# A change to a kernel

A Trainium2 kernel in raw Bass. Each change is traced through the code before it is run; then its result is given, and at the end why.

## The inputs

From the reference program:

~~~python
kernel_name = 'mk_recurrent_d2_jaxref_r4_41cfc6'
~~~

The reference program's inputs, by name, type and shape:

~~~text
L0_attn_x: float32 [4, 1024, 256]
L0_attn_qkv_w: float32 [256, 768]
L0_attn_qkv_b: float32 [768]
L0_attn_proj_w: float32 [256, 256]
L0_attn_proj_b: float32 [256]
L0_attn_rel_bias: float32 [127, 16]
L0_ffn_w_router: float32 [256, 32]
L0_ffn_w_gate: float32 [32, 256, 256]
L0_ffn_w_up: float32 [32, 256, 256]
L0_ffn_w_down: float32 [32, 256, 256]
L1_attn_Wq: float32 [256, 256]
L1_attn_bq: float32 [256]
L1_attn_Wk: float32 [256, 256]
L1_attn_bk: float32 [256]
L1_attn_Wv: float32 [256, 256]
L1_attn_bv: float32 [256]
L1_ffn_Wg: float32 [256, 8]
L1_ffn_bg: float32 [8]
L1_ffn_W1: float32 [8, 256, 1024]
L1_ffn_b1: float32 [8, 1024]
L1_ffn_W2: float32 [8, 1024, 256]
L1_ffn_b2: float32 [8, 256]
~~~

## The kernel

This version passes the check below. Parts that the changes do not touch are left out, as marked.

~~~python
import numpy as np
import concourse.bass as bass
from concourse import mybir
F32 = mybir.dt.float32
I32 = mybir.dt.int32
ALU = mybir.AluOpType
ACT = mybir.ActivationFunctionType
AX = mybir.AxisListType
P = 128
BATCH, SEQ, D = 4, 1024, 256
T = BATCH * SEQ
NT = T // P
KD = D // P
LN_EPS = 1e-5
HEADS, WIN = 16, 64
HD = D // HEADS
PAIRS = HEADS // 2
E0, F0 = 32, 256
CAP = -(-5 * T // (4 * E0))
SLOTS0 = E0 * CAP
E1, F1, TOPK = 8, 1024, 2
PAIR_SLOTS, SINGLE_SLOTS = T * TOPK // (2 * P), E1 - 1
SLOT_TILES = [2] * PAIR_SLOTS + [1] * SINGLE_SLOTS
SLOT_AT = [sum(SLOT_TILES[:n]) for n in range(len(SLOT_TILES))]
NSLOT = len(SLOT_TILES)
TILES1 = sum(SLOT_TILES)
SLOTS1 = TILES1 * P
SPARE_ROWS = (PAIR_SLOTS - 1) * 2 * P - (PAIR_SLOTS * 2 + SINGLE_SLOTS) * P
assert (T * TOPK + E1 * (P - 1)) // P <= TILES1
KF1, WEXP = F1 // P, KD * F1 + F1 // P * D + F1 // P + D
UNIT_EPS, TOPK_EPS = 1e-8, 1e-8
HALF = D // 2 + 1
CONST_COLS = {}
def constants():
    p = np.arange(P)
    parts = [
# ... lines 37 to 42 left out
        ("iota0", np.tile(np.arange(E0), (P, 1))),
        ("iota0_low", np.tile(np.arange(E0) - E0, (P, 1))),
        ("iota1_low", np.tile(np.arange(E1) - E1, (P, 1))),
        ("result_row", (np.arange(TOPK * NT) * P)[None, :] + p[:, None] + 1),
        ("row_no", np.tile(np.arange(P), (P, 1))),
        ("slot_start", np.tile(np.array(SLOT_AT) * P, (P, 1))),
    ]
    at = 0
# ... lines 51 to 57 left out
    dft = np.concatenate([np.cos(ang), -np.sin(ang), alt[:, None]], 1)
    dft[:, P] = 0.0
    w = np.where(f == 0, 1.0, 2.0)[:, None] / D
    inv = np.concatenate([(w * np.cos(ang.T))[:, 0:HALF], (-w * np.sin(ang.T))[:, 1:HALF - 1],
                          np.tile(alt[0:HALF] / D, (P, 1))], 1)
    return const, dft.astype(np.float32), inv.astype(np.float32)
CONSTS = constants()
class Waits:
    def __init__(self, engine):
        self.engine, self.seen = engine, {}
    def wait_ge(self, sem, value):
        if self.seen.get(sem, 0) < value:
            self.engine.wait_ge(sem, value)
            self.seen[sem] = value
class Count:
    def __init__(self):
        self.n = 0
    def step(self):
        self.n += 1
        return 1
class Use:
    def __init__(self, bank, before, filled, emptied):
        self.bank, self.before, self.filled, self.emptied = bank, before, filled, emptied
class Banks:
    def __init__(self):
        self.fills, self.frees, self.use = [0] * 8, [0] * 8, {}
    def take(self, item, bank, frees=1):
        before = self.frees[bank]
        self.fills[bank] += 1
        self.frees[bank] += frees
        self.use[item] = Use(bank, before, self.fills[bank], self.frees[bank])
GT = 4 * CAP // P
GROUP = 4
UNITS, UW, UT, SR, PR0, STEPS = NT // 2, 4, 2 * P, 2, 5, 2 * NT
QUADS, RR = PAIRS // 2, 4
QUARTERS = NT // 4
EARLY_STEPS, FIRST_EXPERT_STEP, LAST_EXPERT_STEP = 10, 11, 62
PUT_TILES, GOT = 4, 4
EXPERT_PIECES = GT + 2 * E0
class Order:
    def __init__(self, banks):
        self.banks, self.plan, self.clock, self.late = banks, [], 0, []
        self.last, self.turn = {}, 0
    def settle(self, until):
        while self.late and self.late[0][0] <= until:
            self.plan.append(self.late.pop(0)[2])
    def need(self, item):
        for due, _, pending in list(self.late):
            if pending == item:
                self.settle(due)
    def add(self, what, *at):
        self.settle(self.clock)
        self.plan.append((what, *at))
    def later(self, columns, item):
        self.late.append((self.clock + columns, len(self.plan) + len(self.late), item))
        self.late.sort()
    def spare(self):
        self.turn += 1
        return SPARE[self.turn % len(SPARE)]
    def take(self, item, bank):
        for read in self.last.pop(bank, ()):
            self.need(read)
        self.banks.take(item, bank)
    def product(self, what, *at, bank=None, columns, frees=1, then):
        bank = self.spare() if bank is None else bank
        for item in self.last.get(bank, ()):
            self.need(item)
        self.add(what, *at)
        self.banks.take((what, *at), bank, frees)
        self.clock += columns
        self.last[bank] = [(name, *at) for name, _ in then]
        for name, lag in then:
            self.later(lag, (name, *at))
SPARE = (2, 3, 6, 7)
def schedule0(banks):
    order = Order(banks)
    add, need = order.add, order.need
    def q(unit):
        order.product("q", unit, columns=8 * UT, then=[("q_out", 100)])
    def k(unit):
        order.product("k", unit, columns=8 * UT, frees=2, then=[("k_out", 100)])
    def v(unit):
        order.product("v", unit, columns=8 * UT, frees=2, then=[("v_out", 100)])
    def score(s):
        need(("q_out", s // UW))
        need(("k_out", s // UW))
        order.product("score", s, bank=s % 2, columns=4 * UT, then=[("score_out", 100), ("exp", 3700), ("share", 4600)])
    def pturn(s):
        need(("share", s))
        order.product("pturn", s, columns=4 * P, then=[("pt_out", 100)])
    def pv(t):
        need(("pt_out", 2 * t + 1))
        need(("v_out", t // 2))
        order.product("pv", t, columns=8 * P, then=[("even", 100), ("odd", 700)])
    def proj(t):
        need(("odd", t))
        order.product("proj", t, columns=4 * D, then=[("s_out", 100)])
    def rows(n):
        order.product("rows", n, columns=2 * P, then=[("rows_out", 100)])
    def gu(ex):
        need(("rows_out", GT * (ex // GROUP) + GT - 1))
        order.product("gu", ex, bank=4, columns=16 * CAP, then=[("tanh", 100), ("gate", 800)])
    def down(ex):
        need(("gate", ex))
        order.product("down", ex, columns=8 * D, frees=2, then=[("y_out", 100)])
    def turn(layer, g, tiles=8):
        for t in range(g, g + tiles, 2):
            order.take(("turn", layer, t // 2), (4, 5)[(t // 2) % 2])
        add("turn", layer, g)
    def logits0(g):
        order.product("logits0", g, columns=0, then=[("logits0_out", 0)])
    def fold():
        for n in range(3):
            for c in range(KD):
                order.take(("wf", n, c), c)
        order.take(("bf",), 2)
        order.take(("vp",), 3)
        add("fold")
    def route0_count():
        for i in range(2):
            order.take(("before0", i), 4 + i)
            order.take(("total0", i), 6 + i)
        add("route0_count")
    def route1(g):
        order.product("route1", g, columns=0, then=[("route1_out", 0)])
    def start():
        add("stats", 0, 0)
        add("stats", 0, 8)
        add("norm", 0, 0)
        turn(0, 0)
        add("q_bias")
        add("stats", 0, 16)
        add("norm", 0, 8)
        q(0)
        k(0)
        v(0)
        turn(0, 8)
        add("stats", 0, 24)
        add("norm", 0, 16)
        logits0(0)
        logits0(8)
        turn(0, 16)
        add("norm", 0, 24)
        logits0(16)
        turn(0, 24)
        logits0(24)
        for g in range(0, NT, 8):
            need(("logits0_out", g))
        add("route0_best")
        fold()
    def routing():
        add("route0_hot")
        yield
        route0_count()
        yield
        add("route0_running")
        yield
        add("route0_put")
        add("route0_rows", 0)
        yield
        add("route0_get")
        yield
        for t in range(PUT_TILES, NT, PUT_TILES):
            add("route0_rows", t)
            yield
            if t == 2 * PUT_TILES:
                add("route0_gate")
            yield
    def experts():
        add("load0_first")
        for n in range(GT):
            rows(n)
            yield
        for ex in range(E0):
            grp, j = divmod(ex, GROUP)
            gu(ex)
            if ex + 2 < E0:
                add("load_gu", ex + 2)
            if grp + 1 < E0 // GROUP:
                for t in ((0,), (1,), (2,), (3, 4))[j]:
                    rows((grp + 1) * GT + t)
            yield
            if ex:
                down(ex - 1)
                if 1 < ex + 1 < E0:
                    add("load_down", ex + 1)
            yield
        down(E0 - 1)
# ... lines 246 to 263 left out
    def advance(generator):
        return next(generator, generator) is generator
    route, ffn, pieces = routing(), experts(), [0]
    def side(half):
        if advance(route):
            wanted = (half - 2 * FIRST_EXPERT_STEP + 1) * EXPERT_PIECES // (2 * (LAST_EXPERT_STEP - FIRST_EXPERT_STEP))
            while pieces[0] < min(wanted, EXPERT_PIECES + 1):
                advance(ffn)
                pieces[0] += 1
    start()
    score(0)
    score(1)
    for s in range(STEPS + 4):
        u, g = divmod(s, UW)
        if s + 2 < STEPS:
# ... lines 279 to 294 left out
CH = 2 * P
CHUNKS, PER_BATCH = T // CH, SEQ // CH
QQ, KK, VV = 0, 1, 2
HR, FIRST_H_BANK = 3, 2
WR = 3
XR = 3
YR = 6
ROWS_AT_ONCE = 8
ROW_GROUPS = [(k, t) for t in range(0, NT, ROWS_AT_ONCE) for k in range(TOPK)]
XS_AT = CHUNKS + 3
def schedule1(banks):
    plan, turns = [], {"spectra": 0}
    def add(what, *at):
        item = (what, *at)
        plan.append(item)
        if what == "spectra":
            for n in (KK, VV, QQ):
                turns["spectra"] += 1
                banks.take(("spectra", at[0], n), turns["spectra"] % 2)
        elif what == "nyq_count":
            banks.take(("nyq_upto",), 2)
            banks.take(("nyq_total",), 3)
        elif what == "route1_count":
            banks.take(("before1",), 4)
            banks.take(("total1",), 5)
        elif what in ("rows_of", "inverse"):
            banks.take(item, 7)
        elif what == "xg_turn":
            banks.take(item, 6)
        elif what == "w1":
            if at[0] == 0:
                for c in range(HR):
                    banks.take((*item, c), FIRST_H_BANK + c)
        elif what == "w2":
            banks.take(item, 5)
# ... lines 330 to 374 left out
def build(nc, a, out):
    top, SBUF_END = [16512], 229344
    def place(name, shape, dtype=F32):
        size = 4
        for n in shape[1:]:
            size *= n
        t = nc.alloc_sbuf_tensor_at(name, list(shape), dtype, offset=top[0])
        top[0] += -(-size // 32) * 32
        assert top[0] <= SBUF_END, (name, top[0])
        return t
    def dram(name, shape):
        return nc.dram_tensor(name, shape, F32, kind="Internal").ap()
    signal = nc.alloc_semaphore
    PS = nc.alloc_psum_tensor("PS", [P, 8, 512], F32)
# ... lines 389 to 391 left out
    use = banks.use
    full = [signal(f"bank{b}_full") for b in range(8)]
    free = [signal(f"bank{b}_free") for b in range(8)]
# ... lines 395 to 405 left out
    C = {n: const[:, lo:hi] for n, (lo, hi) in CONST_COLS.items()}
# ... lines 407 to 415 left out
    stats = place("stats", [P, NT, 6])
    mean_var = place("mean_var", [P, NT, 2])
    rstd = place("rstd", [P, NT])
    NB = D + 1
    RN = E1 + 3
    router1 = place("router1", [P, KD, RN])
    router1_out = place("router1_out", [P, NT, RN])
    router1_b = place("router1_b", [P, E1])
    bn = place("bn", [P, 3, KD])
    bf = place("bf", [P, 3, 2])
    nyq_b = place("nyq_b", [P, 3])
    persistent_top = top[0]
    X = place("X", [P, NT, D])
    xn_base = top[0]
    XN = place("XN", [P, NT, D])
    after_xn = top[0]
    XT0 = place("XT0", [P, NT // 2, KD, 2 * P])
    top[0] = after_xn
    S = place("S", [P, NT, D])
    late_base = top[0]
    XT1 = place("XT1", [P, NT // 2, KD, 2 * P])
    work = top[0]
    top[0] = SBUF_END - 12 * D
    zeros = place("zeros", [P, D])
    top[0] = work
    router0 = place("router0", [P, KD, E0])
    qkv_w = place("qkv_w", [P, KD, 3 * D])
    qkv_w_top = top[0]
    proj_w = place("proj_w", [P, KD, D])
    qkv_b = place("qkv_b", [P, 3 * KD])
    q_bias = place("q_bias", [P, 2, KD])
# ... lines 447 to 453 left out
    top[0] = late_base
# ... lines 455 to 457 left out
    totals0 = place("totals0", [P, E0, NT])
    running0 = place("running0", [P, E0, NT])
    reset0 = place("reset0", [P, E0, NT])
    assert top[0] <= work
    top[0] = l0_work
    q2_base = top[0]
    Q2 = place("Q2", [P, 2, KD, UW, 2, WIN])
    KB = place("KB", [P, KD, UW, 4, WIN])
    after_kb = top[0]
    VB = place("VB", [P, 2, UW, QUADS, 2, 2 * HD])
    sc = place("sc", [P, SR, KD, 4, WIN])
    sc_max = place("sc_max", [P, SR, KD * 4])
    prob_base = top[0]
    prob = place("prob", [P, PR0, PAIRS, WIN])
    PT = place("PT", [P, 2, 2, QUADS, P])
    after_pt = top[0]
    row_sum = place("row_sum", [P, RR, PAIRS])
    OT = place("OT", [P, 2, KD, P])
    y0 = place("y0", [P, 2, 2, D])
    top[0] = late_base
    rows0 = place("rows0", [P, 2, D])
    rowsT = place("rowsT", [P, 2, KD, GROUP * CAP])
    wgt0 = place("wgt0", [P, 2, 3, KD, F0])
    silu0 = place("silu0", [P, 2, KD, CAP])
    hT0 = place("hT0", [P, 2, KD, CAP])
    assert top[0] <= work
    top[0] = prob_base
    dft = place("dft", [P, KD, NB])
    Wn = place("Wn", [P, 3, KD, D])
    WF0 = place("WF0", [P, 3, KD, NB])
    b_rep = place("b_rep", [P, KD, P])
    v_rep = place("v_rep", [P, KD, P])
    assert top[0] <= after_pt
    top[0] = q2_base
    got0 = place("got0", [P, GOT, 4, D])
    assert top[0] <= after_kb
    top[0] = prob_base
    mix_tanh = place("mix_tanh", [P, 2, 4, D])
    assert top[0] <= after_pt
    top[0] = after_xn
# ... lines 498 to 530 left out
    top[0] = work
    Wf = place("Wf", [P, 3, KD, NB])
    assert top[0] <= qkv_w_top
    top[0] = qkv_w_top
# ... lines 535 to 540 left out
    Z = place("Z", [P, 3, 3, 2, CH])
    SQ = place("SQ", [P, 2, 3, 2, CH])
    MAG = place("MAG", [P, 3, 3, CH])
    PR = place("PR", [P, 2, 4, CH])
    RUN = place("RUN", [P, 2, 2, CH])
    U = place("U", [P, 2, 2, CH])
    s1 = place("s1", [P, 2, 2, D])
    KF = KF1
    top[0] = persistent_top
    WE = place("WE", [P, WR, WEXP])
# ... lines 551 to 555 left out
    top[0] = persistent_top + -(-4 * WR * WEXP // 32) * 32
# ... lines 557 to 559 left out
    top[0] = after_xn
# ... lines 561 to 563 left out
    top[0] = late_base
    xs = [place(f"xs{q}", [P, 2, 4, D]) for q in range(QUARTERS // 2)]
    assert top[0] <= work
    top[0] = work
    xs += [place(f"xs{q}", [P, 2, 4, D]) for q in range(QUARTERS // 2, QUARTERS)]
    top[0] = persistent_top
# ... lines 570 to 574 left out
    filled = signal("pool_filled")
    router0_in, qkv_w_in, attn_in = signal("router0_in"), signal("qkv_w_in"), signal("attn_in")
    router1_in, dft_in = signal("router1_in"), signal("dft_in")
    wn_in = [signal(f"wn{n}_in") for n in range(3)]
# ... lines 579 to 585 left out
    sc_max_done, sc_sub_done = signal("sc_max_done"), signal("sc_sub_done")
    row_sum_done, inv_sum_done, prob_ready = signal("row_sum_done"), signal("inv_sum_done"), signal("prob_ready")
    even_heads, v_rep_done = signal("even_heads"), signal("v_rep_done")
    bf_part = signal("bf_part")
    b_rep_done, bf_done, rn_done, wf_saved = signal("b_rep_done"), signal("bf_done"), signal("rn_done"), signal("wf_saved")
    rows_in = [signal(f"rows0_{i}_in") for i in range(2)]
    gu_in = [signal(f"gate_up{i}_in") for i in range(2)]
    dn_in = [signal(f"down{i}_in") for i in range(2)]
# ... lines 594 to 600 left out
    def wait_layer0_end(w):
        u = use["proj", NT - 1]
        w.wait_ge(free[u.bank], u.emptied)
        for i in range(2):
            w.wait_ge(y0_out[i], 16 * E0)
# ... lines 606 to 624 left out
    def wait_x_free(w):
        w.wait_ge(x1_saved, 16 * QUARTERS)
        w.wait_ge(xn_saved, 16 * QUARTERS)
        last = use["turn", 1, NT // 2 - 1]
        w.wait_ge(full[last.bank], last.filled)
    def wait_rows_known(w):
        w.wait_ge(rows_ready, 2)
        w.wait_ge(weight1_ready, TOPK)
    def wait_attn1_end(w):
        for i in range(2):
            w.wait_ge(s1_saved[i], 16 * (CHUNKS // 2))
        w.wait_ge(ran, 2 * CHUNKS)
        w.wait_ge(summed, 2 * CHUNKS)
    def wait_experts_read(w):
        for n in (NSLOT - 2, NSLOT - 1):
            u = use["w2", n]
            w.wait_ge(full[u.bank], u.filled)
    def v_of(PS, u, win, g):
        rows = PS[64 * win:64 * win + 64, u.bank, :]
        return rows.rearrange("p (j i g n) -> p j i g n", j=2, i=QUADS, g=2)[:, :, :, g, :]
    def tensor(e):
        w = Waits(e)
        def fill_from(u):
            w.wait_ge(free[u.bank], u.before)
        def emptied(item):
            w.wait_ge(free[use[item].bank], use[item].emptied)
        def turn(layer, g):
            w.wait_ge(const_in, 16)
            for pair in range(g // 2, g // 2 + (2 if layer else 4)):
                u = use["turn", layer, pair]
                fill_from(u)
                out_v = PS[:, u.bank, :].rearrange("p (k n) -> p k n", k=KD)
                for k in range(KD):
                    for j in range(2):
                        w.wait_ge(ln_xn, NT * layer + 2 * pair + j + 1)
                        m = e.transpose(out_v[:, k, j * P:(j + 1) * P], XN[:, 2 * pair + j, k * P:(k + 1) * P], ident)
                m.then_inc(full[u.bank], 1)
        def fold():
            for n in range(3):
                w.wait_ge(wn_in[n], 16)
                w.wait_ge(dft_in, 48)
                for c in range(KD):
                    u = use["wf", n, c]
                    fill_from(u)
                    for k in range(KD):
                        m = e.matmul(PS[:, c, 0:NB], Wn[:, n, k, c * P:(c + 1) * P], dft[:, k, :], start=k == 0,
                                     stop=k == KD - 1)
                    m.then_inc(full[c], 1)
                fill_from(use["bf",])
                for part in range(2):
                    for k in range(KD):
                        m = e.matmul(PS[:, 2, 2 * n + part:2 * n + part + 1], dft[:, k, part * P:(part + 1) * P],
                                     bn[:, n, k:k + 1], start=k == 0, stop=k == KD - 1)
                m.then_inc(bf_part, 1)
                w.wait_ge(b_rep_done, n + 1)
                for k in range(KD):
                    m = e.matmul(PS[:, 2, 8 + n:9 + n], b_rep[:, k, :], dft[:, k, D:NB], start=k == 0, stop=k == KD - 1)
            m.then_inc(full[2], 1)
            u = use["vp",]
            w.wait_ge(attn_in, 64)
            w.wait_ge(v_rep_done, 1)
            fill_from(u)
            for c in range(KD):
                m = e.matmul(PS[:, u.bank, 0:D], v_rep[:, c, :], proj_w[:, c, :], start=c == 0, stop=c == KD - 1)
            m.then_inc(full[u.bank], 1)
        for what, *at in plan0:
            if what == "turn":
                turn(*at)
# ... lines 693 to 732 left out
                                     qkv_w[:, k, 2 * D:3 * D], start=k == 0, stop=k == KD - 1)
                m.then_inc(full[u.bank], 1)
            elif what == "fold":
                fold()
            elif what == "score":
                s, = at
                unit, win = divmod(s, UW)
# ... lines 740 to 748 left out
            elif what == "pturn":
                step, = at
                u = use["pturn", step]
                w.wait_ge(prob_ready, step + 1)
                fill_from(u)
                for i in range(QUADS):
                    m = e.transpose(PS[:, u.bank, i * P:(i + 1) * P],
# ... lines 756 to 772 left out
            elif what == "proj":
                t, = at
                u = use["proj", t]
                w.wait_ge(attn_in, 64)
                emptied(("pv", t))
                fill_from(u)
# ... lines 779 to 915 left out
    def vector(e):
        w = Waits(e)
        step, nyq_n, inv_n, bind_n = Count(), Count(), Count(), Count()
        def filled_by(u):
            w.wait_ge(full[u.bank], u.filled)
        def group_of(layer, g):
            return ((4, NT // 8 + g // 4 + 1) if layer else (8, g // 8 + 1))
# ... lines 923 to 935 left out
        def normalize(layer, g):
            n, nth = group_of(layer, g)
            w.wait_ge(ln_root, nth)
            e.reciprocal(rstd[:, g:g + n], rstd[:, g:g + n]).then_inc(ln_rstd, 1)
            w.wait_ge(ln_rstd, nth)
            for t in range(g, g + n):
                e.tensor_scalar(XN[:, t, :], X[:, t, :], mean_var[:, t, 0:1], rstd[:, t:t + 1], ALU.subtract,
                                ALU.mult).then_inc(ln_xn, 1)
        def over_experts(v, n_e):
            return v.unsqueeze(2).to_broadcast([P, NT, n_e])
        def over_tiles(v, n_e):
            return v.unsqueeze(1).to_broadcast([P, NT, n_e])
        def routed():
            w.wait_ge(route, step.n)
        def first_best(scores, best, iota_low, n_e, tmp, hot, first):
            routed()
            e.tensor_tensor(tmp, scores, over_experts(best, n_e), ALU.is_equal).then_inc(route, step.step())
            routed()
            e.scalar_tensor_tensor(out=tmp, in0=tmp, scalar=-float(n_e), in1=over_tiles(iota_low, n_e), op0=ALU.mult,
                                   op1=ALU.add).then_inc(route, step.step())
            routed()
            e.tensor_reduce(first, tmp, AX.X, ALU.min).then_inc(route, step.step())
            routed()
            e.tensor_scalar(first, first, float(n_e), None, ALU.add).then_inc(route, step.step())
            routed()
            return e.tensor_tensor(hot, over_tiles(iota_low, n_e), over_experts(first, n_e), ALU.is_equal)
        def make_reset(reset):
            e.memset(reset, 1.0).then_inc(route, step.step())
            routed()
            e.memset(reset[:, :, 0:1], 0.0).then_inc(reset_ready, 1)
# ... lines 966 to 988 left out
        for what, *at in plan0:
# ... lines 990 to 1067 left out
            elif what == "v_out":
# ... lines 1069 to 1071 left out
                filled_by(u)
                w.wait_ge(attn_in, 64)
                w.wait_ge(filled, 3)
                if unit >= 2:
# ... lines 1076 to 1080 left out
            elif what == "score_out":
                s, = at
                u, r = use["score", s], s % SR
                filled_by(u)
                w.wait_ge(attn_in, 64)
                w.wait_ge(exp_done, s - SR + 1)
                flat = sc[:, r, :, :, :].rearrange("p c g k -> p (c g k)")
                e.tensor_tensor(flat, PS[:, u.bank, :], rel[:, :, :, :].rearrange("p c g k -> p (c g k)"),
# ... lines 1089 to 1096 left out
            elif what == "share":
                s, = at
                w.wait_ge(exp_done, s + 1)
                w.wait_ge(prob_ready, s - RR + 1)
                e.tensor_reduce(row_sum[:, s % RR, :], prob[:, s % PR0, :, :], AX.X, ALU.add).then_inc(row_sum_done, 1)
                w.wait_ge(row_sum_done, s + 1)
                e.reciprocal(row_sum[:, s % RR, :], row_sum[:, s % RR, :]).then_inc(inv_sum_done, 1)
            elif what == "odd":
                t, = at
                u = use["pv", t]
                w.wait_ge(even_heads, t + 1)
                av = PS[:, u.bank, :].rearrange("p (c e n) -> p c e n", c=KD, e=2)
                e.scalar_tensor_tensor(out=OT[:, t % 2, :, :], in0=av[:, :, 1, :], scalar=C["head_half"][:, 1:2],
                                       in1=OT[:, t % 2, :, :], op0=ALU.mult, op1=ALU.add).then_inc(free[u.bank], 1)
            elif what == "fold":
                u = use["vp",]
                filled_by(u)
                w.wait_ge(attn_in, 64)
                e.tensor_tensor(proj_b[:, :], PS[:, u.bank, 0:D], proj_b[:, :], ALU.add).then_inc(free[u.bank], 1)
                w.wait_ge(free[u.bank], u.emptied)
# ... lines 1117 to 1142 left out
            elif what == "mix_gate":
                q, = at
                i = q % GOT
                w.wait_ge(got_in[i], 64 * (q // GOT + 1))
                w.wait_ge(gate_ready, 1)
                for j in range(4):
# ... lines 1149 to 1162 left out
        def nyq_done():
            w.wait_ge(nyq_step, nyq_n.n)
        def inv_done():
            w.wait_ge(inv_step, inv_n.n)
        for what, *at in plan1:
# ... lines 1168 to 1256 left out
                    e.tensor_tensor_scan(rows_end[:, i, :], C["ones"][:, 0:E1], rows_f[:, i, :], 0.0, ALU.mult,
                                         ALU.add).then_inc(route, step.step())
# ... lines 1259 to 1422 left out
            elif what == "w2":
# ... lines 1424 to 1431 left out
                e.tensor_tensor(y1[:, n % YR, 0:tiles, :], PS[:, u.bank, 0:tiles * D].rearrange("p (j d) -> p j d", d=D),
                                b2[n % WR].unsqueeze(1).to_broadcast([P, tiles, D]), ALU.add).then_inc(free[u.bank], 1)
            elif what == "last":
                for q in range(QUARTERS):
# ... lines 1436 to 1447 left out
    def scalar(e):
        w = Waits(e)
        def filled_by(u):
            w.wait_ge(full[u.bank], u.filled)
        for what, *at in plan0:
# ... lines 1453 to 1457 left out
            elif what == "turn":
                layer, g = at
                XT = XT1 if layer else XT0
                for pair in range(g // 2, g // 2 + (2 if layer else 4)):
                    u = use["turn", layer, pair]
                    filled_by(u)
                    e.activation(XT[:, pair, :, :], PS[:, u.bank, :].rearrange("p (k n) -> p k n", k=KD),
                                 ACT.Copy).then_inc(free[u.bank], 1)
            elif what == "route0_get":
                w.wait_ge(centered0, 1)
                e.activation(logit0[:, :, :], logit0[:, :, :], ACT.Exp).then_inc(exp0_ready, 1)
            elif what == "q_out":
# ... lines 1470 to 1482 left out
            elif what == "k_out":
                unit, = at
                u = use["k", unit]
                filled_by(u)
                w.wait_ge(attn_in, 64)
                w.wait_ge(filled, 3)
                if unit:
# ... lines 1490 to 1506 left out
                for g in range(2):
                    m = e.activation(VB[64 * g:64 * g + 64, unit % 2, 1:UW:2, :, g, :], v_of(PS, u, 1, g), ACT.Copy)
                m.then_inc(free[u.bank], 1)
            elif what == "fold":
                w.wait_ge(attn_in, 64)
                e.activation(v_rep[:, :, :], qkv_b[:, 2 * KD:3 * KD].unsqueeze(2).to_broadcast([P, KD, P]),
                             ACT.Copy).then_inc(v_rep_done, 1)
                for n in range(3):
                    for c in range(KD):
                        filled_by(use["wf", n, c])
                        e.activation(WF0[:, n, c, :], PS[:, c, 0:NB], ACT.Copy).then_inc(free[c], 1)
                    w.wait_ge(dft_in, 48)
                    w.wait_ge(bf_part, n + 1)
                    e.activation(b_rep[:, :, :], bn[:, n, :].unsqueeze(2).to_broadcast([P, KD, P]), ACT.Copy).then_inc(
                        b_rep_done, 1)
                filled_by(use["bf",])
                e.activation(bf[:, :, :], PS[:, 2, 0:6].rearrange("p (n r) -> p n r", n=3), ACT.Copy).then_inc(bf_done, 1)
                e.activation(nyq_b[:, :], PS[:, 2, 8:11], ACT.Copy).then_inc(free[2], 1)
                for c in range(KD):
                    w.wait_ge(free[c], use["wf", 2, c].emptied)
                e.activation(router1[:, :, E1:RN].rearrange("p k n -> p n k"), WF0[:, :, :, D], ACT.Copy).then_inc(rn_done, 1)
            elif what == "exp":
                s, = at
                if s < EARLY_STEPS:
                    w.wait_ge(early_sub_done, s + 1)
                else:
                    w.wait_ge(sc_sub_done, s - EARLY_STEPS + 1)
                if s < PR0:
                    w.wait_ge(free[2], use["bf",].emptied)
                    w.wait_ge(wf_saved, 16)
                    w.wait_ge(full[3], use["vp",].filled)
                else:
                    last = use["pturn", s - PR0]
                    w.wait_ge(full[last.bank], last.filled)
                e.activation(prob[:, s % PR0, :, :], sc[:, s % SR, :, :, :].rearrange("p c g k -> p (c g) k"),
                             ACT.Exp).then_inc(exp_done, 1)
            elif what == "pt_out":
# ... lines 1544 to 1547 left out
                if t >= 2:
                    last = use["pv", t - 2]
                    w.wait_ge(full[last.bank], last.filled)
                e.activation(PT[:, t % 2, win, :, :].rearrange("p i n -> p (i n)"), PS[:, u.bank, :], ACT.Copy).then_inc(
                    free[u.bank], 1)
            elif what == "even":
# ... lines 1554 to 1660 left out
    def gpsimd(e):
# ... lines 1662 to 1667 left out
        e.dma_start(table0.rearrange("(p r) d -> p r d", p=P),
                    zeros[:, :].unsqueeze(1).to_broadcast([P, SLOTS0 // P, D])).then_inc(table0_zeroed, 16)
        for what, *at in plan0:
            if what == "route0_rows":
                w.wait_ge(put_ready, 1)
                w.wait_ge(ln_xn, NT)
                w.wait_ge(table0_zeroed, 16)
                for t in range(at[0], at[0] + PUT_TILES):
                    e.indirect_dma_start(
                        out=table0, out_offset=bass.IndirectOffsetOnAxis(ap=slot_put[:, t:t + 1], axis=0),
                        in_=XN[:, t, :], in_offset=None, bounds_check=SLOTS0 - 1, oob_is_err=False).then_inc(scattered0, 16)
# ... lines 1679 to 1685 left out
                                ALU.subtract).then_inc(sc_sub_done, 1)
            elif what == "share":
                s, = at
                w.wait_ge(inv_sum_done, s + 1)
                e.tensor_tensor(prob[:, s % PR0, :, :], prob[:, s % PR0, :, :],
                                row_sum[:, s % RR, :].unsqueeze(2).to_broadcast([P, PAIRS, WIN]),
                                ALU.mult).then_inc(prob_ready, 1)
            elif what == "y_out":
                ex, = at
# ... lines 1695 to 1699 left out
            elif what == "mix_silu":
                q, = at
                w.wait_ge(silu_ready, q + 1)
                for t in range(4 * q, 4 * q + 4):
                    u = use["proj", t]
                    w.wait_ge(free[u.bank], u.emptied)
                e.tensor_tensor(S[:, 4 * q:4 * q + 4, :], got0[:, q % GOT, :, :], S[:, 4 * q:4 * q + 4, :], ALU.mult).then_inc(
                    scaled0, 1)
            elif what == "mix_gather":
# ... lines 1709 to 1716 left out
                else:
                    w.wait_ge(scaled0, q - GOT + 1)
                for j in range(4):
                    t = 4 * q + j
# ... lines 1721 to 1767 left out
    def sync(e):
        w = Waits(e)
        def load_rows0(n):
            if n >= 2:
                u = use["rows", n - 2]
                w.wait_ge(full[u.bank], u.filled)
            e.dma_start(rows0[:, n % 2, :], table0[n * P:(n + 1) * P, :]).then_inc(rows_in[n % 2], 16)
        def load_gate_up(ex):
            if ex >= 2:
                u = use["gu", ex - 2]
                w.wait_ge(full[u.bank], u.filled)
            for n, name in enumerate(("w_gate", "w_up")):
                e.dma_start(wgt0[:, ex % 2, n, :, :], a[name][ex].rearrange("(k p) n -> p k n", p=P)).then_inc(gu_in[ex % 2], 16)
        def load_down(ex):
            if ex >= 2:
                u = use["down", ex - 2]
                w.wait_ge(full[u.bank], u.filled)
            e.dma_start(wgt0[:, ex % 2, 2, :, :], a["w_down"][ex].rearrange("(k p) n -> p k n", p=P)).then_inc(dn_in[ex % 2], 16)
        def load_x(q):
            e.dma_start(X[:, 4 * q:4 * q + 4, :], x_view[:, 4 * q:4 * q + 4, :]).then_inc(x_in[q], 16)
# ... lines 1788 to 1792 left out
        for q in range(4, QUARTERS):
            load_x(q)
        e.dma_start(proj_w[:, :, :], a["proj_w"].rearrange("(k p) n -> p k n", p=P)).then_inc(attn_in, 16)
        e.dma_start(qkv_b[:, :], a["qkv_b"]).then_inc(attn_in, 16)
        e.dma_start(proj_b[:, :], a["proj_b"].partition_broadcast(P)).then_inc(attn_in, 16)
        e.dma_start(rel[:, :, :, :], a["rel"]).then_inc(attn_in, 16)
        e.dma_start(router1[:, :, 0:E1], a["Wg"].rearrange("(k p) e -> p k e", p=P)).then_inc(router1_in, 16)
        e.dma_start(dft[:, :, :], a["dft"].rearrange("(k p) n -> p k n", p=P)).then_inc(dft_in, 16)
        e.dma_start(router1_b[:, :], a["bg"].partition_broadcast(P)).then_inc(dft_in, 16)
        e.dma_start(bn[:, :, :], a["attn1_b"]).then_inc(dft_in, 16)
        for n, name in enumerate(("Wq", "Wk", "Wv")):
            e.dma_start(Wn[:, n, :, :], a[name].rearrange("(k p) n -> p k n", p=P)).then_inc(wn_in[n], 16)
        for what, *at in plan0:
            if what == "fold":
                for c in range(KD):
                    w.wait_ge(free[c], use["wf", 2, c].emptied)
                e.dma_start(wf_dram, WF0[:, :, :, :].rearrange("p n k f -> p (n k f)")).then_inc(wf_saved, 16)
            elif what == "load0_first":
                w.wait_ge(gate_ready, 1)
# ... lines 1812 to 1833 left out
        def load_xs(q):
            four = slice(4 * q, 4 * q + 4)
            e.dma_start(xs[q][:, 0, :, :], x1_view[:, four, :]).then_inc(x_in[q], 16)
            e.dma_start(xs[q][:, 1, :, :], s1_view[:, four, :]).then_inc(x_in[q], 16)
        for what, *at in plan1:
            if what == "layer1_first":
                u = use["v", UNITS - 1]
                w.wait_ge(full[u.bank], u.filled)
                w.wait_ge(wf_saved, 16)
                e.dma_start(Wf[:, :, :, :].rearrange("p n k f -> p (n k f)"), wf_dram).then_inc(wf_in, 16)
                wait_layer0_end(w)
# ... lines 1845 to 1883 left out
def kernel(**inputs):
# ... lines 1885 to 1887 left out
    const, dft, inv = CONSTS
# ... lines 1889 to 1909 left out
    for name, v in data.items():
        arrays[f"in_{name}"] = np.ascontiguousarray(v)
        a[name] = nc.dram_tensor(f"in_{name}", v.shape, mybir.dt.from_np(v.dtype), kind="ExternalInput").ap()
    out = nc.dram_tensor("out", (T, D), F32, kind="ExternalOutput").ap()
# ... lines 1914 to 1917 left out
~~~

## The check

Each version is built for the chip and then run in the instruction-level simulator with its race detector on. The run must end, and the outputs must be finite and agree with the reference within bounds. A version can fail by a data race, a semaphore race, a deadlock, NaN or inf, wrong values, a read of memory that it has not written, or a refusal by the build. The simulator fills memory that was never written with NaN and refuses most reads of bytes that still belong to an earlier tile. The race detector takes semaphore waits and drains, with what follows from them, as order. Queue order serves between TensorE's matmuls and transposes, except in the row-tile case below; on another engine it does not order a compute instruction's write after an earlier compute instruction's read, whatever the distance. It also counts as data races, when nothing orders them, two engines on one PSUM bank and 32-partition quadrant, reads included; two matmuls from different row tiles of one tiling mode into one bank and quadrant; and two Pool instructions in which different Q7 cores both read or both write the same 16 partitions, the cores being counted from each operand's start partition. A wait on an engine's compute instruction covers its earlier compute instructions. Most reads of SBUF or PSUM bytes last written under another tensor's name are refused, padding included.

## Change 1, to the kernel above

~~~diff
--- before.py
+++ after.py
@@ -88,11 +88,11 @@
         self.use[item] = Use(bank, before, self.fills[bank], self.frees[bank])
 GT = 4 * CAP // P
 GROUP = 4
-UNITS, UW, UT, SR, PR0, STEPS = NT // 2, 4, 2 * P, 2, 5, 2 * NT
+UNITS, UW, UT, SR, PR0, STEPS = NT // 2, 4, 2 * P, 2, 4, 2 * NT
 QUADS, RR = PAIRS // 2, 4
 QUARTERS = NT // 4
-EARLY_STEPS, FIRST_EXPERT_STEP, LAST_EXPERT_STEP = 10, 11, 62
-PUT_TILES, GOT = 4, 4
+EARLY_STEPS, FIRST_EXPERT_STEP, LAST_EXPERT_STEP = 8, 9, 62
+GOT, NB = 4, D + 1
 EXPERT_PIECES = GT + 2 * E0
 class Order:
     def __init__(self, banks):
@@ -166,13 +166,12 @@
         add("turn", layer, g)
     def logits0(g):
         order.product("logits0", g, columns=0, then=[("logits0_out", 0)])
-    def fold():
-        for n in range(3):
-            for c in range(KD):
-                order.take(("wf", n, c), c)
-        order.take(("bf",), 2)
-        order.take(("vp",), 3)
-        add("fold")
+    def fold(n, c):
+        order.product("fold", n, c, columns=4 * NB, then=[("fold_out", 100)])
+    def fold_biases():
+        order.product("fold_biases", columns=28 * P, then=[("fold_biases_out", 100)])
+    def fold_v_bias():
+        order.product("fold_v_bias", columns=4 * D, then=[("fold_v_bias_out", 100)])
     def route0_count():
         for i in range(2):
             order.take(("before0", i), 4 + i)
@@ -194,35 +193,37 @@
         turn(0, 8)
         add("stats", 0, 24)
         add("norm", 0, 16)
+        add("norm", 0, 24)
         logits0(0)
         logits0(8)
         turn(0, 16)
-        add("norm", 0, 24)
+        turn(0, 24)
         logits0(16)
-        turn(0, 24)
         logits0(24)
         for g in range(0, NT, 8):
             need(("logits0_out", g))
         add("route0_best")
-        fold()
+        add("route0_hot")
+        score(0)
+        score(1)
+        route0_count()
+        add("route0_running")
+        add("route0_put")
     def routing():
-        add("route0_hot")
+        fold_v_bias()
         yield
-        route0_count()
+        for n in range(3):
+            for c in range(KD):
+                fold(n, c)
+                yield
+            if n == 0:
+                add("route0_get")
+            elif n == 1:
+                add("route0_exp")
+                add("fold_bias_terms")
+        fold_biases()
+        add("route0_gate")
         yield
-        add("route0_running")
-        yield
-        add("route0_put")
-        add("route0_rows", 0)
-        yield
-        add("route0_get")
-        yield
-        for t in range(PUT_TILES, NT, PUT_TILES):
-            add("route0_rows", t)
-            yield
-            if t == 2 * PUT_TILES:
-                add("route0_gate")
-            yield
     def experts():
         add("load0_first")
         for n in range(GT):
@@ -416,7 +417,6 @@
     stats = place("stats", [P, NT, 6])
     mean_var = place("mean_var", [P, NT, 2])
     rstd = place("rstd", [P, NT])
-    NB = D + 1
     RN = E1 + 3
     router1 = place("router1", [P, KD, RN])
     router1_out = place("router1_out", [P, NT, RN])
@@ -435,7 +435,7 @@
     late_base = top[0]
     XT1 = place("XT1", [P, NT // 2, KD, 2 * P])
     work = top[0]
-    top[0] = SBUF_END - 12 * D
+    top[0] = SBUF_END - 4 * D
     zeros = place("zeros", [P, D])
     top[0] = work
     router0 = place("router0", [P, KD, E0])
@@ -458,6 +458,8 @@
     totals0 = place("totals0", [P, E0, NT])
     running0 = place("running0", [P, E0, NT])
     reset0 = place("reset0", [P, E0, NT])
+    Wn = place("Wn", [P, 3, KD, D])
+    v_rep = place("v_rep", [P, KD, P])
     assert top[0] <= work
     top[0] = l0_work
     q2_base = top[0]
@@ -474,6 +476,10 @@
     row_sum = place("row_sum", [P, RR, PAIRS])
     OT = place("OT", [P, 2, KD, P])
     y0 = place("y0", [P, 2, 2, D])
+    WF0 = place("WF0", [P, 3, KD, NB])
+    dft = place("dft", [P, KD, NB])
+    bn_alt = place("bn_alt", [P, KD, 3])
+    assert top[0] <= SBUF_END - 4 * D
     top[0] = late_base
     rows0 = place("rows0", [P, 2, D])
     rowsT = place("rowsT", [P, 2, KD, GROUP * CAP])
@@ -481,13 +487,6 @@
     silu0 = place("silu0", [P, 2, KD, CAP])
     hT0 = place("hT0", [P, 2, KD, CAP])
     assert top[0] <= work
-    top[0] = prob_base
-    dft = place("dft", [P, KD, NB])
-    Wn = place("Wn", [P, 3, KD, D])
-    WF0 = place("WF0", [P, 3, KD, NB])
-    b_rep = place("b_rep", [P, KD, P])
-    v_rep = place("v_rep", [P, KD, P])
-    assert top[0] <= after_pt
     top[0] = q2_base
     got0 = place("got0", [P, GOT, 4, D])
     assert top[0] <= after_kb
@@ -586,8 +585,8 @@
     sc_max_done, sc_sub_done = signal("sc_max_done"), signal("sc_sub_done")
     row_sum_done, inv_sum_done, prob_ready = signal("row_sum_done"), signal("inv_sum_done"), signal("prob_ready")
     even_heads, v_rep_done = signal("even_heads"), signal("v_rep_done")
-    bf_part = signal("bf_part")
-    b_rep_done, bf_done, rn_done, wf_saved = signal("b_rep_done"), signal("bf_done"), signal("rn_done"), signal("wf_saved")
+    bn_alt_done, early_prob_ready = signal("bn_alt_done"), signal("early_prob_ready")
+    bf_done, rn_done, wf_saved = signal("bf_done"), signal("rn_done"), signal("wf_saved")
     rows_in = [signal(f"rows0_{i}_in") for i in range(2)]
     gu_in = [signal(f"gate_up{i}_in") for i in range(2)]
     dn_in = [signal(f"down{i}_in") for i in range(2)]
@@ -659,34 +658,6 @@
                         w.wait_ge(ln_xn, NT * layer + 2 * pair + j + 1)
                         m = e.transpose(out_v[:, k, j * P:(j + 1) * P], XN[:, 2 * pair + j, k * P:(k + 1) * P], ident)
                 m.then_inc(full[u.bank], 1)
-        def fold():
-            for n in range(3):
-                w.wait_ge(wn_in[n], 16)
-                w.wait_ge(dft_in, 48)
-                for c in range(KD):
-                    u = use["wf", n, c]
-                    fill_from(u)
-                    for k in range(KD):
-                        m = e.matmul(PS[:, c, 0:NB], Wn[:, n, k, c * P:(c + 1) * P], dft[:, k, :], start=k == 0,
-                                     stop=k == KD - 1)
-                    m.then_inc(full[c], 1)
-                fill_from(use["bf",])
-                for part in range(2):
-                    for k in range(KD):
-                        m = e.matmul(PS[:, 2, 2 * n + part:2 * n + part + 1], dft[:, k, part * P:(part + 1) * P],
-                                     bn[:, n, k:k + 1], start=k == 0, stop=k == KD - 1)
-                m.then_inc(bf_part, 1)
-                w.wait_ge(b_rep_done, n + 1)
-                for k in range(KD):
-                    m = e.matmul(PS[:, 2, 8 + n:9 + n], b_rep[:, k, :], dft[:, k, D:NB], start=k == 0, stop=k == KD - 1)
-            m.then_inc(full[2], 1)
-            u = use["vp",]
-            w.wait_ge(attn_in, 64)
-            w.wait_ge(v_rep_done, 1)
-            fill_from(u)
-            for c in range(KD):
-                m = e.matmul(PS[:, u.bank, 0:D], v_rep[:, c, :], proj_w[:, c, :], start=c == 0, stop=c == KD - 1)
-            m.then_inc(full[u.bank], 1)
         for what, *at in plan0:
             if what == "turn":
                 turn(*at)
@@ -733,7 +704,36 @@
                                      qkv_w[:, k, 2 * D:3 * D], start=k == 0, stop=k == KD - 1)
                 m.then_inc(full[u.bank], 1)
             elif what == "fold":
-                fold()
+                n, c = at
+                u = use["fold", n, c]
+                w.wait_ge(wn_in[n], 16)
+                w.wait_ge(dft_in, 48)
+                fill_from(u)
+                for k in range(KD):
+                    m = e.matmul(PS[:, u.bank, 0:NB], Wn[:, n, k, c * P:(c + 1) * P], dft[:, k, :], start=k == 0,
+                                 stop=k == KD - 1)
+                m.then_inc(full[u.bank], 1)
+            elif what == "fold_biases":
+                u = use["fold_biases",]
+                w.wait_ge(dft_in, 48)
+                w.wait_ge(bn_alt_done, 1)
+                fill_from(u)
+                for n in range(3):
+                    for part in range(2):
+                        for k in range(KD):
+                            e.matmul(PS[:, u.bank, 2 * n + part:2 * n + part + 1], dft[:, k, part * P:(part + 1) * P],
+                                     bn[:, n, k:k + 1], start=k == 0, stop=k == KD - 1)
+                for k in range(KD):
+                    m = e.matmul(PS[:, u.bank, 8:11], C["ones"], bn_alt[:, k, :], start=k == 0, stop=k == KD - 1)
+                m.then_inc(full[u.bank], 1)
+            elif what == "fold_v_bias":
+                u = use["fold_v_bias",]
+                w.wait_ge(attn_in, 64)
+                w.wait_ge(v_rep_done, 1)
+                fill_from(u)
+                for c in range(KD):
+                    m = e.matmul(PS[:, u.bank, 0:D], v_rep[:, c, :], proj_w[:, c, :], start=c == 0, stop=c == KD - 1)
+                m.then_inc(full[u.bank], 1)
             elif what == "score":
                 s, = at
                 unit, win = divmod(s, UW)
@@ -749,7 +749,10 @@
             elif what == "pturn":
                 step, = at
                 u = use["pturn", step]
-                w.wait_ge(prob_ready, step + 1)
+                if step < EARLY_STEPS:
+                    w.wait_ge(early_prob_ready, step + 1)
+                else:
+                    w.wait_ge(prob_ready, step - EARLY_STEPS + 1)
                 fill_from(u)
                 for i in range(QUADS):
                     m = e.transpose(PS[:, u.bank, i * P:(i + 1) * P],
@@ -1097,10 +1100,16 @@
             elif what == "share":
                 s, = at
                 w.wait_ge(exp_done, s + 1)
-                w.wait_ge(prob_ready, s - RR + 1)
+                if s >= RR + EARLY_STEPS:
+                    w.wait_ge(prob_ready, s - RR - EARLY_STEPS + 1)
                 e.tensor_reduce(row_sum[:, s % RR, :], prob[:, s % PR0, :, :], AX.X, ALU.add).then_inc(row_sum_done, 1)
                 w.wait_ge(row_sum_done, s + 1)
                 e.reciprocal(row_sum[:, s % RR, :], row_sum[:, s % RR, :]).then_inc(inv_sum_done, 1)
+                if s < EARLY_STEPS:
+                    w.wait_ge(inv_sum_done, s + 1)
+                    e.tensor_tensor(prob[:, s % PR0, :, :], prob[:, s % PR0, :, :],
+                                    row_sum[:, s % RR, :].unsqueeze(2).to_broadcast([P, PAIRS, WIN]),
+                                    ALU.mult).then_inc(early_prob_ready, 1)
             elif what == "odd":
                 t, = at
                 u = use["pv", t]
@@ -1108,8 +1117,12 @@
                 av = PS[:, u.bank, :].rearrange("p (c e n) -> p c e n", c=KD, e=2)
                 e.scalar_tensor_tensor(out=OT[:, t % 2, :, :], in0=av[:, :, 1, :], scalar=C["head_half"][:, 1:2],
                                        in1=OT[:, t % 2, :, :], op0=ALU.mult, op1=ALU.add).then_inc(free[u.bank], 1)
-            elif what == "fold":
-                u = use["vp",]
+            elif what == "fold_bias_terms":
+                w.wait_ge(dft_in, 48)
+                e.tensor_tensor(bn_alt[:, :, :], bn[:, :, :].rearrange("p n k -> p k n"),
+                                dft[:, :, D:NB].to_broadcast([P, KD, 3]), ALU.mult).then_inc(bn_alt_done, 1)
+            elif what == "fold_v_bias_out":
+                u = use["fold_v_bias",]
                 filled_by(u)
                 w.wait_ge(attn_in, 64)
                 e.tensor_tensor(proj_b[:, :], PS[:, u.bank, 0:D], proj_b[:, :], ALU.add).then_inc(free[u.bank], 1)
@@ -1463,7 +1476,7 @@
                     filled_by(u)
                     e.activation(XT[:, pair, :, :], PS[:, u.bank, :].rearrange("p (k n) -> p k n", k=KD),
                                  ACT.Copy).then_inc(free[u.bank], 1)
-            elif what == "route0_get":
+            elif what == "route0_exp":
                 w.wait_ge(centered0, 1)
                 e.activation(logit0[:, :, :], logit0[:, :, :], ACT.Exp).then_inc(exp0_ready, 1)
             elif what == "q_out":
@@ -1507,23 +1520,24 @@
                 for g in range(2):
                     m = e.activation(VB[64 * g:64 * g + 64, unit % 2, 1:UW:2, :, g, :], v_of(PS, u, 1, g), ACT.Copy)
                 m.then_inc(free[u.bank], 1)
-            elif what == "fold":
+            elif what == "q_bias":
                 w.wait_ge(attn_in, 64)
                 e.activation(v_rep[:, :, :], qkv_b[:, 2 * KD:3 * KD].unsqueeze(2).to_broadcast([P, KD, P]),
                              ACT.Copy).then_inc(v_rep_done, 1)
+            elif what == "fold_out":
+                n, c = at
+                u = use["fold", n, c]
+                filled_by(u)
+                e.activation(WF0[:, n, c, :], PS[:, u.bank, 0:NB], ACT.Copy).then_inc(free[u.bank], 1)
+            elif what == "fold_biases_out":
+                u = use["fold_biases",]
+                filled_by(u)
+                e.activation(bf[:, :, :], PS[:, u.bank, 0:6].rearrange("p (n r) -> p n r", n=3), ACT.Copy).then_inc(bf_done, 1)
+                e.activation(nyq_b[:, :], PS[:, u.bank, 8:11], ACT.Copy).then_inc(free[u.bank], 1)
                 for n in range(3):
                     for c in range(KD):
-                        filled_by(use["wf", n, c])
-                        e.activation(WF0[:, n, c, :], PS[:, c, 0:NB], ACT.Copy).then_inc(free[c], 1)
-                    w.wait_ge(dft_in, 48)
-                    w.wait_ge(bf_part, n + 1)
-                    e.activation(b_rep[:, :, :], bn[:, n, :].unsqueeze(2).to_broadcast([P, KD, P]), ACT.Copy).then_inc(
-                        b_rep_done, 1)
-                filled_by(use["bf",])
-                e.activation(bf[:, :, :], PS[:, 2, 0:6].rearrange("p (n r) -> p n r", n=3), ACT.Copy).then_inc(bf_done, 1)
-                e.activation(nyq_b[:, :], PS[:, 2, 8:11], ACT.Copy).then_inc(free[2], 1)
-                for c in range(KD):
-                    w.wait_ge(free[c], use["wf", 2, c].emptied)
+                        wf = use["fold", n, c]
+                        w.wait_ge(free[wf.bank], wf.emptied)
                 e.activation(router1[:, :, E1:RN].rearrange("p k n -> p n k"), WF0[:, :, :, D], ACT.Copy).then_inc(rn_done, 1)
             elif what == "exp":
                 s, = at
@@ -1531,11 +1545,7 @@
                     w.wait_ge(early_sub_done, s + 1)
                 else:
                     w.wait_ge(sc_sub_done, s - EARLY_STEPS + 1)
-                if s < PR0:
-                    w.wait_ge(free[2], use["bf",].emptied)
-                    w.wait_ge(wf_saved, 16)
-                    w.wait_ge(full[3], use["vp",].filled)
-                else:
+                if s >= PR0:
                     last = use["pturn", s - PR0]
                     w.wait_ge(full[last.bank], last.filled)
                 e.activation(prob[:, s % PR0, :, :], sc[:, s % SR, :, :, :].rearrange("p c g k -> p (c g) k"),
@@ -1668,11 +1678,11 @@
         e.dma_start(table0.rearrange("(p r) d -> p r d", p=P),
                     zeros[:, :].unsqueeze(1).to_broadcast([P, SLOTS0 // P, D])).then_inc(table0_zeroed, 16)
         for what, *at in plan0:
-            if what == "route0_rows":
+            if what == "route0_put":
                 w.wait_ge(put_ready, 1)
                 w.wait_ge(ln_xn, NT)
                 w.wait_ge(table0_zeroed, 16)
-                for t in range(at[0], at[0] + PUT_TILES):
+                for t in range(NT):
                     e.indirect_dma_start(
                         out=table0, out_offset=bass.IndirectOffsetOnAxis(ap=slot_put[:, t:t + 1], axis=0),
                         in_=XN[:, t, :], in_offset=None, bounds_check=SLOTS0 - 1, oob_is_err=False).then_inc(scattered0, 16)
@@ -1686,6 +1696,8 @@
                                 ALU.subtract).then_inc(sc_sub_done, 1)
             elif what == "share":
                 s, = at
+                if s < EARLY_STEPS:
+                    continue
                 w.wait_ge(inv_sum_done, s + 1)
                 e.tensor_tensor(prob[:, s % PR0, :, :], prob[:, s % PR0, :, :],
                                 row_sum[:, s % RR, :].unsqueeze(2).to_broadcast([P, PAIRS, WIN]),
@@ -1803,9 +1815,11 @@
         for n, name in enumerate(("Wq", "Wk", "Wv")):
             e.dma_start(Wn[:, n, :, :], a[name].rearrange("(k p) n -> p k n", p=P)).then_inc(wn_in[n], 16)
         for what, *at in plan0:
-            if what == "fold":
-                for c in range(KD):
-                    w.wait_ge(free[c], use["wf", 2, c].emptied)
+            if what == "fold_biases_out":
+                for n in range(3):
+                    for c in range(KD):
+                        wf = use["fold", n, c]
+                        w.wait_ge(free[wf.bank], wf.emptied)
                 e.dma_start(wf_dram, WF0[:, :, :, :].rearrange("p n k f -> p (n k f)")).then_inc(wf_saved, 16)
             elif what == "load0_first":
                 w.wait_ge(gate_ready, 1)
~~~

### Trace

1. The hunks in order.
- Constants: `PR0` 5 to 4, `EARLY_STEPS` 10 to 8, `FIRST_EXPERT_STEP` 11 to 9. `PUT_TILES` goes and `NB` becomes global.
- `schedule0`: `fold()` is split into `fold(n, c)`, `fold_biases` and `fold_v_bias`, on spare banks 2, 3, 6, 7.
- `start()`: `norm`/`turn` reordered; `route0_hot`, `score(0)`, `score(1)`, `route0_count`, `route0_running` and `route0_put` added. `routing()` now yields the folds, `route0_get`, `route0_exp`, `fold_bias_terms` and `route0_gate`.
- SBUF: `zeros` to `SBUF_END - 4 * D`; `Wn` and `v_rep` after `reset0`; `WF0`, `dft`, `bn_alt` after `y0`; `b_rep` removed.
- Semaphores: `bf_part` and `b_rep_done` out; `bn_alt_done` and `early_prob_ready` in.
- Tensor: three fold branches, and `pturn` waits on one of two semaphores.
- Vector: `share` normalizes steps below 8 itself; `fold_bias_terms` and `fold_v_bias_out` are new.
- Scalar: `route0_exp`, `q_bias`, `fold_out`, `fold_biases_out`; `exp` loses its fold waits.
- Gpsimd: scatters move to `route0_put`, and `share` skips early steps.
- Sync: the `WF0` save moves to `fold_biases_out`.

2. Space. `zeros` is 256*4 = 1024 bytes from 229344-1024 = 228320, ending exactly at 229344. `WF0` is 3*2*257*4 = 6168, padded to 6176; `dft` is 2056, padded to 2080; `bn_alt` is 24, padded to 32. `prob` loses 8*64*4 = 2048. The base of that stack is left out, so its total cannot be formed. In the late region `totals0`, `running0` and `reset0` take 4096 each, `Wn` 6144 and `v_rep` 1024. That is 19456 of `XT1`'s 32768, beside tensors that are left out. No refusal can be shown.

3. Is `Wn` overwritten while the folds still read it? `rows0` (2048) and `rowsT` (2*2*640*4 = 10240) put `wgt0` at 12288 to 24576 of the late region, so `silu0` and `hT0`, placed after it, can overlap `Wn`. These tensors belong to `experts()`, advanced only once `routing()` is exhausted. In `fold_biases_out` sync waits `w.wait_ge(free[wf.bank], wf.emptied)` for all six folds. Each such free follows the ScalarE copy of a finished matmul, so all fold reads of `Wn` are covered. `v_rep` is read by `fold_v_bias`, earlier on TensorE, and is covered with them. The item is due 100 columns after `fold_biases`, before the next half step's expert pieces on the printed column counts.

4. Are the new operands legal and right? `C["ones"]` as stationary needs 128 columns; its width is in the left-out part of `constants`. The sum over p of `bn * dft[D]` against ones equals the old `b_rep` product. The accumulation groups in the bias bank run one after another in disjoint columns. The Trainium skill says that a first matmul clears bits but not data, so finished columns survive. `dft[:, :, D:NB]` is [P, 2, 1], broadcast to [P, 2, 3], and VectorE reads only SBUF there.

5. Early `share`. For s = 0 to 7 VectorE does the reduce, reciprocal and multiply, waiting for `exp_done`, `row_sum_done` and `inv_sum_done` in between. `pturn` 0 to 7 waits `early_prob_ready` 1 to 8; step 8 waits `prob_ready` 1, which Pool gives for its first step, s = 8. `row_sum` reuse: s = 12 needs `prob_ready` 1, the multiply of step 8, and 12 % 4 = 8 % 4. For s = 8 to 11 the former user, 4 to 7, was on VectorE, and `pturn` of the step `PR0` = 4 earlier gates `exp`. The counts agree if each s occurs once.

6. Does each s occur once? The diff adds to the end of `start()`:
`add("route0_hot")`, `score(0)`, `score(1)`, `route0_count()`.
The unchanged tail of `schedule0` reads `start()`, `score(0)`, `score(1)`, `for s in range(STEPS + 4):`. No hunk touches it. The hunk headers confirm this: the schedule hunk runs from old 194 for 35 lines to new 193 for 37, and the next is old 416, new 417. The offset is +1 at both, with nothing in between. The plan therefore holds `("score", 0)` twice and `("score", 1)` twice.

7. Effect on the bank books. `score` passes `bank=s % 2`, so step 0 takes bank 0. Before it nothing in layer 0 uses bank 0: `q`, `k`, `v` and `logits0` take spare banks, `turn` takes 4 and 5, and the old `wf` fills of banks 0 and 1 are gone. First take: before 0, filled 1, emptied 1. `product` then reaches the second `score(0)`: `self.last[0]` makes it settle `exp` and `share` of step 0, and `banks.take` gives before 1, filled 2, emptied 2. `self.use[item] = Use(...)` is keyed by the item, so the second record replaces the first. Bank 1 and step 1 go the same way.

8. Emission. Do engines see the final record? `plan0` is made before the emission loops, and these look up `use["score", s]` by key. VectorE at the first `score_out` of step 0 runs `filled_by(u)`, which is `full[0] >= 2`. Only the second `score(0)` on TensorE can bring `full[0]` to 2.

9. TensorE. The body of its `score` branch (lines 740 to 748) is left out. Every printed bank fill calls `fill_from(u)`, which is `w.wait_ge(free[u.bank], u.before)`. With that, the first `score(0)` waits `free[0] >= 1`. The only release of bank 0 at that point is VectorE's `score_out` of step 0, itself waiting for `full[0] >= 2`. TensorE waits for VectorE and VectorE for TensorE.

10. If the hidden lines had no such wait, would it pass? The second `score(0)` would write bank 0 without waiting for a read of the first fill, and `score_out`, `exp` and `share` would run twice for steps 0 and 1. `early_prob_ready` would then gain ten increments for eight early steps, so `pturn` of step 2 (needing 3) could pass on the repeated step 0. That also fails, as a race or wrong values.

11. Remaining places. `route0_put` issues all 32 scatters after `put_ready`, `ln_xn >= NT` and `table0_zeroed`. `route0_exp` waits `centered0` and follows `route0_get`. `fold_biases` waits `bn_alt_done`, given by an item placed before it that waits only on `dft_in`. Other uses of `PUT_TILES` in left-out lines cannot be seen.

12. Ranking. The doubled scores are certain in the plan and are met as soon as layer 0's first score starts, before folds, expert loads or routed rows. With a bank wait before the fill, neither TensorE nor VectorE can proceed on any schedule. The forecast is a hang at `score(0)`; the left-out score body is the only reservation about the kind of failure.

Verdict before the run: it deadlocks (chance of passing: 4 in 100).

### Result

The version deadlocked.

~~~text
DeadlockException: Deadlock detected!
simulate(): machine quiescent with 56 timeline(s) still parked — deadlock:
  core 0 I-10614: parked on SemWait { wait: SyncWait { sync_type: semaphore, id: 114, ant_name: Some("bank6_free"), wait_mode: sem_ge_imm, wait_value: Some(5), wait_reg: None }, receive_overhead_ns: 0 }
  core 0 I-377: parked on SemWait { wait: SyncWait { sync_type: semaphore, id: 108, ant_name: Some("bank0_free"), wait_mode: sem_ge_imm, wait_value: Some(1), wait_reg: None }, receive_overhead_ns: 29 }
  core 0 I-4908: parked on SemWait { wait: SyncWait { sync_type: semaphore, id: 100, ant_name: Some("bank0_full"), wait_mode: sem_ge_imm, wait_value: Some(2), wait_reg: None }, receive_overhead_ns: 7 }
[cut]
~~~

## Trying a fix

Steps 6 to 9 found this fault. "bank0_full" at 2 is VectorE's `filled_by(u)` in `score_out`; "bank0_free" at 1 is likely the second fill's `u.before`, waited on before the first fill. The message is cut, and "bank6_free" at 5 likely follows. Each score must be planned once; the change's earlier calls stay.

~~~diff
--- before.py
+++ after.py
@@ -273,6 +273,4 @@
                 pieces[0] += 1
     start()
-    score(0)
-    score(1)
     for s in range(STEPS + 4):
         u, g = divmod(s, UW)
~~~

With the tail's two calls gone, `score` 0 records before 0 and filled 1 on bank 0, and `score` 1 the same on bank 1, so both engines can start. The change's order, scores ahead of `route0_count`, is kept. Early increments match eight steps again. What remains is what the hang hid: left-out lines that meet the new fold order, and memory shared by moved tensors. No printed line shows another fault. Chance of passing: 77 in 100.

The patched version passed the check.

The run confirms that planning each score once removes the hang, and that the check finds nothing behind it; the patched version was not run on a chip. The patch cures the fault and gives up no part of the change, since the scores stay ahead of `route0_count`. Deleting the pair inside `start()` would be another place to mend, at the cost of that order. Which instructions the `bank0_free` and `bank6_free` waits belong to was partly a guess at left-out lines, marked as likely.

## Why change 1 failed

The rule comes from the code: an item may be taken only once, because `self.use[item] = Use(...)` keeps one record per key and a second take replaces the counts of the first. Before the change the two calls after `start()` stood alone, with none inside `start()`, so each score had one record.

A chip would hang too (not run): the two semaphore waits are in the program and can never be met.

The trace in hindsight. The forecast was right, and steps 6 to 8 decided it. Step 9 rested on the left-out score branch, reasoning from the other printed fills; the parked bank wait in the message bears it out. Step 10, for a missing wait, therefore does not apply. The pass of the patched version also settles the open doubts on space (step 2), the width of `C["ones"]` (step 4) and left-out uses of `PUT_TILES` (step 11) as far as the check goes.

To carry over. When a change moves scheduled items into a helper, check that the old calls are gone: where bank records are kept by item key, a repeated item overwrites the counts of its first use, and its waits can become unmeetable.
